# Hand-synchronised raw Bass kernel for a pre-LN attention plus binarised-FFN layer, pipelined across batches

A Trainium2 kernel in raw Bass, reviewed for correctness before it was run.

## The reference

~~~python
import numpy as np
import jax
import jax.numpy as jnp
def _softmax(x, axis=-1):
    return jax.nn.softmax(x, axis=axis)
def _gelu(x):
    return jax.nn.gelu(x, approximate=True)
def _silu(x):
    return jax.nn.silu(x)
def _sigmoid(x):
    return jax.nn.sigmoid(x)
def _layernorm(x, axis=-1, eps=1e-05):
    m = jnp.mean(x, axis=axis, keepdims=True)
    v = jnp.var(x, axis=axis, keepdims=True)
    return (x - m) / jnp.sqrt(v + eps)
def _scatter_add(tgt, idx, src, axis=0):
    return tgt.at[idx].add(src)
def _segment_sum(src, seg, n):
    return jax.ops.segment_sum(src, seg, n)
kernel_name = 'mk_seq_preln_d1_jaxref_r4_927b5d'
def setup_inputs(seed: int=0):
    np.random.seed(seed)
    _w = jnp.asarray
    def _L0_attn_setup():
        import jax, jax.numpy as jnp
        import numpy as np
        B, S, D = (4, 512, 256)
        def _gaussian_mask(seq_len, dtype):
            pos = jnp.arange(seq_len, dtype=dtype)
            center = seq_len / 2
            sigma = seq_len / 4
            m = jnp.exp(-0.5 * ((pos - center) / sigma) ** 2)
            return m[None, None, :]
        key = jax.random.key(seed)
        ks = jax.random.split(key, 9)
        sc = 1.0 / np.sqrt(D)
        return {'x': jax.random.normal(ks[0], (B, S, D), dtype=jnp.float32), 'Wq': jax.random.normal(ks[1], (D, D), dtype=jnp.float32) * sc, 'bq': jnp.zeros((D,), dtype=jnp.float32), 'Wk': jax.random.normal(ks[2], (D, D), dtype=jnp.float32) * sc, 'bk': jnp.zeros((D,), dtype=jnp.float32), 'Wv': jax.random.normal(ks[3], (D, D), dtype=jnp.float32) * sc, 'bv': jnp.zeros((D,), dtype=jnp.float32), 'Wo': jax.random.normal(ks[4], (D, D), dtype=jnp.float32) * sc, 'bo': jnp.zeros((D,), dtype=jnp.float32)}
    _L0_attn_in = _L0_attn_setup()
    def _L0_ffn_setup():
        import jax, jax.numpy as jnp
        import numpy as np
        def _binarize(w):
            alpha = jax.lax.stop_gradient(jnp.mean(jnp.abs(w), axis=1, keepdims=True))
            bw = alpha * jnp.sign(w)
            return w + jax.lax.stop_gradient(bw - w)
        key = jax.random.key(seed)
        k1, k2, k3, k4, k5 = jax.random.split(key, 5)
        D, H = (256, 1024)
        x = jax.random.normal(k1, (64, 196, D), dtype=jnp.float32)
        w1 = jax.random.normal(k2, (H, D), dtype=jnp.float32) * 0.02
        b1 = jax.random.normal(k3, (H,), dtype=jnp.float32) * 0.02
        w2 = jax.random.normal(k4, (D, H), dtype=jnp.float32) * 0.02
        b2 = jax.random.normal(k5, (D,), dtype=jnp.float32) * 0.02
        return {'x': x, 'w1': w1, 'b1': b1, 'w2': w2, 'b2': b2}
    _L0_ffn_in = _L0_ffn_setup()
    _d = {'L0_attn_x': _L0_attn_in['x'], 'L0_attn_Wq': _L0_attn_in['Wq'], 'L0_attn_bq': _L0_attn_in['bq'], 'L0_attn_Wk': _L0_attn_in['Wk'], 'L0_attn_bk': _L0_attn_in['bk'], 'L0_attn_Wv': _L0_attn_in['Wv'], 'L0_attn_bv': _L0_attn_in['bv'], 'L0_attn_Wo': _L0_attn_in['Wo'], 'L0_attn_bo': _L0_attn_in['bo'], 'L0_ffn_w1': _L0_ffn_in['w1'], 'L0_ffn_b1': _L0_ffn_in['b1'], 'L0_ffn_w2': _L0_ffn_in['w2'], 'L0_ffn_b2': _L0_ffn_in['b2']}
    _x0 = _d['L0_attn_x']
    _d['L0_attn_x'] = jax.random.normal(jax.random.fold_in(jax.random.key(seed), 1), (16, 1024, 256), dtype=_x0.dtype)
    del _x0
    return _d
def reference(L0_attn_x, L0_attn_Wq, L0_attn_bq, L0_attn_Wk, L0_attn_bk, L0_attn_Wv, L0_attn_bv, L0_attn_Wo, L0_attn_bo, L0_ffn_w1, L0_ffn_b1, L0_ffn_w2, L0_ffn_b2):
    def _L0_attn_ref(x, Wq, bq, Wk, bk, Wv, bv, Wo, bo):
        import jax, jax.numpy as jnp
        import numpy as np
        B, S, D = (4, 512, 256)
        def _gaussian_mask(seq_len, dtype):
            pos = jnp.arange(seq_len, dtype=dtype)
            center = seq_len / 2
            sigma = seq_len / 4
            m = jnp.exp(-0.5 * ((pos - center) / sigma) ** 2)
            return m[None, None, :]
        d = x.shape[-1]
        Q = x @ Wq.T + bq
        K = x @ Wk.T + bk
        V = x @ Wv.T + bv
        scores = jnp.einsum('bqd,bkd->bqk', Q, K) / jnp.sqrt(jnp.asarray(d, x.dtype))
        scores = scores * _gaussian_mask(x.shape[1], x.dtype)
        attn = jax.nn.softmax(scores, axis=-1)
        out = jnp.einsum('bqk,bkd->bqd', attn, V)
        return out @ Wo.T + bo
    def _L0_ffn_ref(x, w1, b1, w2, b2):
        import jax, jax.numpy as jnp
        import numpy as np
        def _binarize(w):
            alpha = jax.lax.stop_gradient(jnp.mean(jnp.abs(w), axis=1, keepdims=True))
            bw = alpha * jnp.sign(w)
            return w + jax.lax.stop_gradient(bw - w)
        bw1 = _binarize(w1)
        h = jnp.einsum('bsd,hd->bsh', x, bw1) + b1
        h = jax.nn.gelu(h, approximate=False)
        bw2 = _binarize(w2)
        out = jnp.einsum('bsh,dh->bsd', h, bw2) + b2
        return out
    x = L0_attn_x
    x = x + _L0_attn_ref(_layernorm(x, axis=-1), L0_attn_Wq, L0_attn_bq, L0_attn_Wk, L0_attn_bk, L0_attn_Wv, L0_attn_bv, L0_attn_Wo, L0_attn_bo)
    x = x + _L0_ffn_ref(_layernorm(x, axis=-1), L0_ffn_w1, L0_ffn_b1, L0_ffn_w2, L0_ffn_b2)
    return x
_drawn_inputs = setup_inputs
def setup_inputs(seed=0):
    import zlib
    import numpy as np
    out = dict(_drawn_inputs(seed))
    spreads = {'L0_attn_bq': (0.0, 0.8),
     'L0_attn_bk': (0.0, 2.0),
     'L0_attn_bv': (0.0, 0.1),
     'L0_attn_bo': (0.0, 0.1)}
    factors = {'L0_ffn_b1': 8.0, 'L0_ffn_b2': 2.948}
    for name, (base, spread) in spreads.items():
        noise = np.random.default_rng([zlib.crc32(name.encode()), seed]).standard_normal(out[name].shape)
        drawn = base * np.exp(spread * noise) if base else spread * noise
        out[name] = jnp.asarray(drawn.astype(out[name].dtype))
    for name, factor in factors.items():
        out[name] = (out[name] * factor).astype(out[name].dtype)
    return out
~~~

## The kernel

A first version; none has passed the check yet.

The kernel runs a whole pre-LN layer (attention, then an FFN with sign-binarised weights) for 16 sequences of 1024 tokens, with each engine's program written by hand and ordered by monotonic semaphores. The preamble folds Wq/Wk into one matrix M and Wv/Wo into one matrix N, absorbs the biases, and turns the FFN weights into transposed signs with separate alpha scales. Products run in float32r with a high and a low part for near-fp32 accuracy. The next batch's layer norm, queries, keys and values overlap the current batch's tail, and SBUF regions with disjoint lifetimes share addresses.

~~~python
from contextlib import ExitStack
import numpy as np
import concourse.bass as bass
from concourse import mybir
F32 = mybir.dt.float32
F32R = mybir.dt.float32r
ACT = mybir.ActivationFunctionType
ALU = mybir.AluOpType
AX_X = mybir.AxisListType.X
P = 128
HALF = 512
EPS = 1e-5
def gaussian_mask_row(seq, tiles):
    pos = np.arange(seq, dtype=np.float32)
    mask = np.exp(np.float32(-0.5) * ((pos - np.float32(seq / 2)) / np.float32(seq / 4)) ** 2)
    return np.ascontiguousarray(mask.astype(np.float32).reshape(P, tiles).T).reshape(-1)
def preln_attention_ffn(nc, x, Wq, bq, Wk, bk, Wv, bv, Wo, bo, w1, b1, w2, b2, mask, out):
    B, S, D = x.shape
    H = w1.shape[0]
    T = S // P
    C = D // P
    J = H // P
    N2 = S // HALF
    TH = T // N2
    PAIRS = B // 2
    QG = C * N2
    VG = T // 2
    SCALE = float(D) ** -0.5
    x_v = x.rearrange("b (p t) d -> b p t d", t=T)
    out_v = out.rearrange("b (p t) d -> b p t d", t=T)
    with ExitStack() as ctx:
        def sb(name, shape, dt=F32, stack=ctx):
            return stack.enter_context(nc.sbuf_tensor(name, shape, dt))
        def sem(name):
            return ctx.enter_context(nc.semaphore(name))
        ident = sb("ident", [P, P])
        ones = sb("ones", [P, P])
        mask_bc = sb("mask_bc", [P, S])
        bias_bc = sb("bias_bc", [P, D])
        b2_bc = sb("b2_bc", [P, D])
        alpha2_bc = sb("alpha2_bc", [P, D])
        alpha1 = sb("alpha1", [P, J])
        alpha2 = sb("alpha2", [P, C])
        cols = sb("cols", [P, J + 3 * C])
        ccol = sb("ccol", [P, C])
        wkt = sb("wkt", [P, C])
        Mh = sb("Mh", [P, C, D], F32R)
        Ml = sb("Ml", [P, C, D], F32R)
        Nh = sb("Nh", [P, C, D], F32R)
        Nl = sb("Nl", [P, C, D], F32R)
        sgn1 = sb("sgn1", [P, C, H], F32R)
        sgn2 = sb("sgn2", [P, J, D], F32R)
        xin = [sb(f"xin{s}", [P, T, D]) for s in range(2)]
        kh = sb("kh", [P, C, S], F32R)
        kl = sb("kl", [P, C, S], F32R)
        qh = sb("qh", [P, C, S], F32R)
        ql = sb("ql", [P, C, S], F32R)
        vh = sb("vh", [P, T, D], F32R)
        vl = sb("vl", [P, T, D], F32R)
        g = sb("g", [P, 2, S])
        ys = sb("ys", [P, 2, D])
        mhalf = sb("mhalf", [P, T])
        st1 = sb("st1", [P, T, 6])
        mv1 = sb("mv1", [P, T, 2])
        ve1 = sb("ve1", [P, T])
        rstd1 = sb("rstd1", [P, T])
        st2 = sb("st2", [P, T, 6])
        mv2 = sb("mv2", [P, T, 2])
        ve2 = sb("ve2", [P, T])
        rstd2 = sb("rstd2", [P, T])
        nmax = sb("nmax", [P, T])
        rsum = sb("rsum", [P, T])
        rinv = sb("rinv", [P, T])
        with ExitStack() as place:
            xn1 = sb("xn1", [P, T, D], F32, place)
            xn2 = sb("xn2", [P, T, D], F32, place)
        with ExitStack() as place:
            x2h = sb("x2h", [P, C, S], F32R, place)
            x2l = sb("x2l", [P, C, S], F32R, place)
            with ExitStack() as inner:
                xh = sb("xh", [P, C, S], F32R, inner)
                xl = sb("xl", [P, C, S], F32R, inner)
                kmf = sb("kmf", [P, C, S], F32, inner)
                prob = sb("prob", [P, 2, S], F32, inner)
                pth = sb("pth", [P, 2, S], F32R, inner)
                ptl = sb("ptl", [P, 2, S], F32R, inner)
            with ExitStack() as inner:
                sb("gap", [P, 3 * C * S], F32, inner)
                wq = sb("wq", [P, C, D], F32, inner)
                wk = sb("wk", [P, C, D], F32, inner)
                wv = sb("wv", [P, C, D], F32, inner)
                wo = sb("wo", [P, C, D], F32, inner)
                wkc = sb("wkc", [P, C, D], F32, inner)
                woT = sb("woT", [P, C, D], F32, inner)
                w1s = sb("w1s", [P, J, D], F32, inner)
                w2s = sb("w2s", [P, C, H], F32, inner)
                neg = sb("neg", [P, J, D], F32, inner)
                rows = sb("rows", [J + 3 * C, P], F32, inner)
                bvb = sb("bvb", [P, C, P], F32, inner)
                diag = sb("diag", [P, C, P], F32, inner)
            gh = sb("gh", [P, J, S], F32R, place)
            gl = sb("gl", [P, J, S], F32R, place)
        ps = ctx.enter_context(nc.psum_tensor("ps", [P, 8, HALF], F32))
        PT_BANK, OUT_BANK = 4, 6
        x_loaded = [sem(f"x_loaded{s}") for s in range(2)]
        wqk_loaded, wvo_loaded, wff_loaded, small_loaded = (
            sem(n) for n in ("wqk_loaded", "wvo_loaded", "wff_loaded", "small_loaded"))
        consts_set, cols_turned, prep_pe, prep_dve, prep_act = (
            sem(n) for n in ("consts_set", "cols_turned", "prep_pe", "prep_dve", "prep_act"))
        y_stored = sem("y_stored")
        stats1, aggr1, vareps1, rstd1_set, xn1_set, xbias_added = (
            sem(n) for n in ("stats1", "aggr1", "vareps1", "rstd1_set", "xn1_set", "xbias_added"))
        x_turned, xh_set, xl_set, km_set, kh_set, kl_set = (
            sem(n) for n in ("x_turned", "xh_set", "xl_set", "km_set", "kh_set", "kl_set"))
        q_summed, qh_set, ql_set, v_summed, vh_set, vl_set = (
            sem(n) for n in ("q_summed", "qh_set", "ql_set", "v_summed", "vh_set", "vl_set"))
        scored, max_set, exp_set, p_turned, pth_set, ptl_set, rinv_set, pv_summed, x1_set = (
            sem(n) for n in ("scored", "max_set", "exp_set", "p_turned", "pth_set", "ptl_set", "rinv_set",
                             "pv_summed", "x1_set"))
        stats2, aggr2, vareps2, rstd2_set, xn2_set, b2_added = (
            sem(n) for n in ("stats2", "aggr2", "vareps2", "rstd2_set", "xn2_set", "b2_added"))
        x2_turned, x2h_set, x2l_set, hidden, gelu_set, gh_set, gl_set = (
            sem(n) for n in ("x2_turned", "x2h_set", "x2l_set", "hidden", "gelu_set", "gh_set", "gl_set"))
        ffn_summed, ffn_scaled, y_set = (sem(n) for n in ("ffn_summed", "ffn_scaled", "y_set"))
        block = ctx.enter_context(nc.Block())
        def slot(s):
            return ps[:, 2 * s:2 * s + 2, :]
        def two(ap):
            return ap.rearrange("p (a n) -> p a n", a=2)
        def half(n):
            return slice(n * HALF, (n + 1) * HALF)
        def tile(t):
            return slice(t * P, (t + 1) * P)
        @block.sync
        def _(sp):
            sp.dma_start(xin[0][:], x_v[0]).then_inc(x_loaded[0], 16)
            sp.dma_start(w1s[:], w1.rearrange("(j p) d -> p j d", p=P)).then_inc(wff_loaded, 16)
            sp.dma_start(w2s[:], w2.rearrange("(c p) h -> p c h", p=P)).then_inc(wff_loaded, 16)
            sp.dma_start(xin[1][:], x_v[1]).then_inc(x_loaded[1], 16)
            def store_and_load(i, s, more):
                b = 2 * i + s
                for n in range(N2):
                    sp.wait_ge(y_set, T * b + TH * (n + 1))
                    sp.dma_start(out_v[b, :, n * TH:(n + 1) * TH, :],
                                 xin[s][:, n * TH:(n + 1) * TH, :]).then_inc(y_stored, 16)
                if more:
                    sp.wait_ge(y_stored, 16 * N2 * (b + 1))
                    sp.dma_start(xin[s][:], x_v[b + 2]).then_inc(x_loaded[s], 16)
            with sp.Fori(0, PAIRS - 1) as i:
                store_and_load(i, 0, True)
                store_and_load(i, 1, True)
            store_and_load(PAIRS - 1, 0, False)
            store_and_load(PAIRS - 1, 1, False)
            sp.wait_ge(y_stored, 16 * N2 * B)
        @block.gpsimd
        def _(pool):
            pool.memset(ident[:], 0.0).then_inc(consts_set, 1)
            pool.memset(ones[:], 1.0).then_inc(consts_set, 1)
            pool.memset(mhalf[:], -0.5).then_inc(consts_set, 1)
            pool.wait_ge(consts_set, 3)
            pool.affine_select(out=ident[:], in_=ident[:], compare_op=ALU.not_equal, fill=1.0, base=0,
                               pattern=[[-1, P]], channel_multiplier=1).then_inc(consts_set, 1)
            def rstd_attention(b):
                pool.wait_ge(aggr1, T * (b + 1))
                pool.tensor_scalar(ve1[:], mv1[:, :, 1], EPS, None, ALU.add).then_inc(vareps1, 1)
                pool.wait_ge(vareps1, b + 1)
                pool.tensor_tensor(rstd1[:], ve1[:], mhalf[:], ALU.pow).then_inc(rstd1_set, 1)
            def rstd_ffn(b, q):
                pool.wait_ge(aggr2, T * b + q + 1)
                pool.tensor_scalar(ve2[:, q:q + 1], mv2[:, q, 1:2], EPS, None, ALU.add).then_inc(vareps2, 1)
                pool.wait_ge(vareps2, T * b + q + 1)
                pool.tensor_tensor(rstd2[:, q:q + 1], ve2[:, q:q + 1], mhalf[:, q:q + 1],
                                   ALU.pow).then_inc(rstd2_set, 1)
            def split_keys(b):
                for n in range(N2):
                    pool.wait_ge(km_set, N2 * b + n + 1)
                    pool.tensor_copy(kh[:, :, half(n)], kmf[:, :, half(n)]).then_inc(kh_set, 1)
                    pool.wait_ge(kh_set, N2 * b + n + 1)
                    pool.tensor_tensor(kl[:, :, half(n)], kmf[:, :, half(n)],
                                       kh[:, :, half(n)].bitcast(F32), ALU.subtract).then_inc(kl_set, 1)
            def add_bias(b, s, t):
                if t == 0:
                    pool.wait_ge(xn1_set, T * (b + 1))
                pool.tensor_tensor(xin[s][:, t, :], xin[s][:, t, :], bias_bc[:], ALU.add).then_inc(xbias_added, 1)
            rstd_attention(0)
            split_keys(0)
            pool.wait_ge(prep_dve, 10)
            for t in range(T):
                add_bias(0, 0, t)
            def batch(i, s, more):
                b = 2 * i + s
                for q in range(TH):
                    rstd_ffn(b, q)
                if more:
                    rstd_attention(b + 1)
                for q in range(TH, T):
                    rstd_ffn(b, q)
                if more:
                    split_keys(b + 1)
                for j in range(J):
                    pool.wait_ge(gelu_set, J * b + j + 1)
                    pool.tensor_copy(gh[:, j, :], g[:, j % 2, :]).then_inc(gh_set, 1)
                    if j == 0:
                        pool.wait_ge(xn2_set, T * (b + 1))
                    pool.tensor_tensor(xin[s][:, j, :], xin[s][:, j, :], b2_bc[:], ALU.add).then_inc(b2_added, 1)
                for t in range(T):
                    if t == 0:
                        pool.wait_ge(b2_added, T * (b + 1))
                    pool.wait_ge(ffn_scaled, T * b + t + 1)
                    pool.tensor_tensor(xin[s][:, t, :], xin[s][:, t, :], ys[:, t % 2, :], ALU.add).then_inc(y_set, 1)
                    if more:
                        add_bias(b + 1, 1 - s, t)
            with pool.Fori(0, PAIRS - 1) as i:
                batch(i, 0, True)
                batch(i, 1, True)
            batch(PAIRS - 1, 0, True)
            batch(PAIRS - 1, 1, False)
        @block.scalar
        def _(act):
            act.dma_start(wq[:], Wq.rearrange("(c p) d -> p c d", p=P)).then_inc(wqk_loaded, 16)
            act.dma_start(wk[:], Wk.rearrange("(c p) d -> p c d", p=P)).then_inc(wqk_loaded, 16)
            act.dma_start(wv[:], Wv.rearrange("(c p) d -> p c d", p=P)).then_inc(wvo_loaded, 16)
            act.dma_start(wo[:], Wo.rearrange("(c p) d -> p c d", p=P)).then_inc(wvo_loaded, 16)
            act.dma_start(rows[0:J, :], b1.rearrange("(j p) -> j p", p=P)).then_inc(small_loaded, 16)
            for n, b_dram in enumerate((bq, bk, bv)):
                act.dma_start(rows[J + C * n:J + C * (n + 1), :],
                              b_dram.rearrange("(c p) -> c p", p=P)).then_inc(small_loaded, 16)
            act.dma_start(mask_bc[:], mask.partition_broadcast(P)).then_inc(small_loaded, 16)
            act.dma_start(bias_bc[:], bo.partition_broadcast(P)).then_inc(small_loaded, 16)
            act.dma_start(b2_bc[:], b2.partition_broadcast(P)).then_inc(small_loaded, 16)
            act.wait_ge(prep_pe, 1)
            act.activation(Mh[:].rearrange("p c d -> p (c d)"), ps[:, 0, :], ACT.Copy, scale=SCALE).then_inc(prep_act, 1)
            act.wait_ge(prep_pe, 4)
            act.activation(Nh[:].rearrange("p c d -> p (c d)"), ps[:, 3, :], ACT.Copy).then_inc(prep_act, 1)
            def hi_rows(b, n):
                act.wait_ge(x_turned, N2 * b + n + 1)
                act.activation(xh[:, :, half(n)], slot(n), ACT.Copy).then_inc(xh_set, 1)
            def hi_queries(b):
                for k in range(QG):
                    n, m = divmod(k, C)
                    act.wait_ge(q_summed, QG * b + k + 1)
                    act.activation(qh[:, m, half(n)], ps[:, PT_BANK + k, :], ACT.Identity,
                                   bias=ccol[:, m:m + 1]).then_inc(qh_set, 1)
            def hi_values(b):
                for k in range(VG):
                    act.wait_ge(v_summed, VG * b + k + 1)
                    act.activation(vh[:, 2 * k:2 * k + 2, :], two(ps[:, PT_BANK + k, :]), ACT.Copy).then_inc(vh_set, 1)
            act.wait_ge(prep_dve, 5)
            for n in range(N2):
                hi_rows(0, n)
            hi_queries(0)
            hi_values(0)
            def exponentials(b, q):
                act.wait_ge(max_set, T * b + q + 1)
                if q == 0:
                    act.wait_ge(ffn_summed, T * b)
                act.activation(two(prob[:, q % 2, :]), slot(q % 2), ACT.Exp, bias=nmax[:, q:q + 1],
                               accum_out=rsum[:, q:q + 1]).then_inc(exp_set, 1)
            def hi_probs(b, q):
                act.wait_ge(p_turned, T * b + q + 1)
                act.activation(two(pth[:, q % 2, :]), ps[:, PT_BANK:PT_BANK + 2, :], ACT.Copy).then_inc(pth_set, 1)
            def batch(i, s, more):
                b = 2 * i + s
                exponentials(b, 0)
                for q in range(T - 1):
                    hi_probs(b, q)
                    exponentials(b, q + 1)
                if more:
                    hi_rows(b + 1, 0)
                hi_probs(b, T - 1)
                if more:
                    hi_rows(b + 1, 1)
                    hi_queries(b + 1)
                for n in range(N2):
                    act.wait_ge(x2_turned, N2 * b + n + 1)
                    act.activation(x2h[:, :, half(n)], slot(n), ACT.Copy).then_inc(x2h_set, 1)
                if more:
                    hi_values(b + 1)
                for j in range(J):
                    act.wait_ge(hidden, J * b + j + 1)
                    if j >= 2:
                        act.wait_ge(gl_set, J * b + j - 1)
                    act.activation(two(g[:, j % 2, :]), slot(1 + j % 2), ACT.Gelu, bias=cols[:, j:j + 1],
                                   scale=alpha1[:, j:j + 1]).then_inc(gelu_set, 1)
            with act.Fori(0, PAIRS - 1) as i:
                batch(i, 0, True)
                batch(i, 1, True)
            batch(PAIRS - 1, 0, True)
            batch(PAIRS - 1, 1, False)
        @block.vector
        def _(dve):
            def stats_attention(b, s, loads, tiles):
                for t in tiles:
                    if t == 0:
                        dve.wait_ge(x_loaded[s], 16 * loads)
                    dve.bn_stats(st1[:, t, :], xin[s][:, t, :]).then_inc(stats1, 1)
            def aggregate_attention(b):
                for t in range(T):
                    dve.wait_ge(stats1, T * b + t + 1)
                    dve.bn_aggr(mv1[:, t, :], st1[:, t, :]).then_inc(aggr1, 1)
            def normalize_attention(b, s, tiles):
                for t in tiles:
                    if t == 0:
                        dve.wait_ge(rstd1_set, b + 1)
                    dve.tensor_scalar(xn1[:, t, :], xin[s][:, t, :], mv1[:, t, 0:1], rstd1[:, t:t + 1],
                                      ALU.subtract, ALU.mult).then_inc(xn1_set, 1)
            def lo_rows(b, n):
                dve.wait_ge(xh_set, N2 * b + n + 1)
                dve.tensor_tensor(xl[:, :, half(n)], slot(n), xh[:, :, half(n)].bitcast(F32),
                                  ALU.subtract).then_inc(xl_set, 1)
            def mask_keys(b, n):
                m = mask_bc[:, half(n)].unsqueeze(1).broadcast_to([P, C, HALF])
                dve.scalar_tensor_tensor(out=kmf[:, :, half(n)], in0=slot(n), scalar=1.0, in1=m,
                                         op0=ALU.add, op1=ALU.mult).then_inc(km_set, 1)
            def lo_queries(b):
                for k in range(QG):
                    n, m = divmod(k, C)
                    dve.wait_ge(qh_set, QG * b + k + 1)
                    dve.scalar_tensor_tensor(out=ql[:, m, half(n)], in0=ps[:, PT_BANK + k, :], scalar=ccol[:, m:m + 1],
                                             in1=qh[:, m, half(n)].bitcast(F32), op0=ALU.add,
                                             op1=ALU.subtract).then_inc(ql_set, 1)
            def lo_values(b):
                for k in range(VG):
                    dve.wait_ge(vh_set, VG * b + k + 1)
                    dve.tensor_tensor(vl[:, 2 * k:2 * k + 2, :], two(ps[:, PT_BANK + k, :]),
                                      vh[:, 2 * k:2 * k + 2, :].bitcast(F32), ALU.subtract).then_inc(vl_set, 1)
            def row_max(b, q):
                dve.wait_ge(scored, T * b + q + 1)
                dve.tensor_reduce(nmax[:, q:q + 1], slot(q % 2), mybir.AxisListType.XY, ALU.max,
                                  negate=True).then_inc(max_set, 1)
            def lo_probs(b, q):
                dve.wait_ge(pth_set, T * b + q + 1)
                dve.tensor_tensor(two(ptl[:, q % 2, :]), ps[:, PT_BANK:PT_BANK + 2, :],
                                  two(pth[:, q % 2, :].bitcast(F32)), ALU.subtract).then_inc(ptl_set, 1)
                dve.reciprocal(rinv[:, q:q + 1], rsum[:, q:q + 1]).then_inc(rinv_set, 1)
            def add_attention(b, s, q):
                dve.wait_ge(pv_summed, T * b + q + 1)
                dve.wait_ge(rinv_set, T * b + q + 1)
                dve.wait_ge(xbias_added, T * b + q + 1)
                dve.scalar_tensor_tensor(out=xin[s][:, q, :], in0=ps[:, OUT_BANK + q % 2, 0:D], scalar=rinv[:, q:q + 1],
                                         in1=xin[s][:, q, :], op0=ALU.mult, op1=ALU.add).then_inc(x1_set, 1)
                dve.wait_ge(x1_set, T * b + q + 1)
                dve.bn_stats(st2[:, q, :], xin[s][:, q, :]).then_inc(stats2, 1)
                dve.wait_ge(stats2, T * b + q + 1)
                dve.bn_aggr(mv2[:, q, :], st2[:, q, :]).then_inc(aggr2, 1)
            def normalize_ffn(b, s, q):
                dve.wait_ge(rstd2_set, T * b + q + 1)
                dve.tensor_scalar(xn2[:, q, :], xin[s][:, q, :], mv2[:, q, 0:1], rstd2[:, q:q + 1],
                                  ALU.subtract, ALU.mult).then_inc(xn2_set, 1)
            stats_attention(0, 0, 1, range(T))
            aggregate_attention(0)
            dve.wait_ge(wqk_loaded, 32)
            dve.tensor_reduce(wkt[:], wk[:], AX_X, ALU.add).then_inc(prep_dve, 1)
            dve.wait_ge(cols_turned, 1)
            dve.tensor_copy(cols[:], ps[:, 7, 0:J + 3 * C]).then_inc(prep_dve, 1)
            dve.wait_ge(prep_dve, 2)
            bq_c, bk_c, bv_c = (cols[:, J + C * n:J + C * (n + 1)] for n in range(3))
            dve.tensor_tensor(wkt[:], bk_c, wkt[:], ALU.subtract).then_inc(prep_dve, 1)
            dve.wait_ge(prep_dve, 3)
            for c in range(C):
                dve.scalar_tensor_tensor(out=wkc[:, c, :], in0=wkt[:, c:c + 1].broadcast_to([P, D]), scalar=1.0 / D,
                                         in1=wk[:, c, :], op0=ALU.mult, op1=ALU.add).then_inc(cols_turned, 1)
            for c in range(C):
                dve.tensor_scalar(bvb[:, c, :], ones[:], bv_c[:, c:c + 1], None, ALU.mult).then_inc(cols_turned, 1)
            normalize_attention(0, 0, range(T))
            dve.wait_ge(prep_pe, 3)
            dve.tensor_copy(woT[:].rearrange("p c d -> p (c d)"), ps[:, 2, :]).then_inc(prep_dve, 1)
            dve.tensor_scalar(ccol[:], ps[:, 1, 0:C], SCALE, None, ALU.mult).then_inc(prep_dve, 1)
            dve.wait_ge(prep_act, 1)
            dve.scalar_tensor_tensor(out=Ml[:].rearrange("p c d -> p (c d)"), in0=ps[:, 0, :], scalar=SCALE,
                                     in1=Mh[:].rearrange("p c d -> p (c d)").bitcast(F32), op0=ALU.mult,
                                     op1=ALU.subtract).then_inc(prep_dve, 1)
            dve.wait_ge(wff_loaded, 32)
            dve.tensor_reduce(alpha1[:], w1s[:], AX_X, ALU.add, apply_absolute_value=True).then_inc(prep_dve, 1)
            dve.tensor_reduce(alpha2[:], w2s[:], AX_X, ALU.add, apply_absolute_value=True).then_inc(prep_dve, 1)
            dve.wait_ge(prep_act, 2)
            dve.tensor_tensor(Nl[:].rearrange("p c d -> p (c d)"), ps[:, 3, :],
                              Nh[:].rearrange("p c d -> p (c d)").bitcast(F32), ALU.subtract).then_inc(prep_dve, 1)
            dve.wait_ge(prep_pe, 5)
            dve.wait_ge(small_loaded, 16 * 7)
            dve.tensor_tensor(bias_bc[:], ps[:, 4, 0:D], bias_bc[:], ALU.add).then_inc(prep_dve, 1)
            dve.tensor_scalar(alpha1[:], alpha1[:], 1.0 / D, None, ALU.mult).then_inc(prep_dve, 1)
            for c in range(C):
                dve.tensor_scalar(diag[:, c, :], ident[:], alpha2[:, c:c + 1], 1.0 / H, ALU.mult, ALU.mult).then_inc(prep_dve, 1)
            w2f, negf = w2s[:].rearrange("p c h -> p (c h)"), neg[:].rearrange("p j d -> p (j d)")
            w1f = w1s[:].rearrange("p j d -> p (j d)")
            dve.tensor_scalar(negf, w1f, 0.0, None, ALU.is_lt).then_inc(prep_dve, 1)
            dve.wait_ge(prep_dve, 14)
            dve.scalar_tensor_tensor(out=w1f, in0=w1f, scalar=0.0, in1=negf, op0=ALU.is_gt,
                                     op1=ALU.subtract).then_inc(prep_dve, 1)
            dve.wait_ge(prep_dve, 15)
            dve.tensor_scalar(negf, w2f, 0.0, None, ALU.is_lt).then_inc(prep_dve, 1)
            dve.wait_ge(prep_dve, 16)
            dve.scalar_tensor_tensor(out=w2f, in0=w2f, scalar=0.0, in1=negf, op0=ALU.is_gt,
                                     op1=ALU.subtract).then_inc(prep_dve, 1)
            dve.wait_ge(prep_pe, 6)
            dve.tensor_copy(alpha2_bc[:], ps[:, 4, D:2 * D]).then_inc(prep_dve, 1)
            for k in range(2 * C):
                dve.wait_ge(prep_pe, 7 + k)
                c, n = divmod(k, 2)
                dve.tensor_copy(sgn1[:, c, half(n)], ps[:, 4 + k, :]).then_inc(prep_dve, 1)
            for k in range(J // 2):
                dve.wait_ge(prep_pe, 7 + 2 * C + k)
                dve.tensor_copy(sgn2[:, 2 * k:2 * k + 2, :], two(ps[:, 4 + k, :])).then_inc(prep_dve, 1)
            for n in range(N2):
                lo_rows(0, n)
                mask_keys(0, n)
            lo_queries(0)
            lo_values(0)
            row_max(0, 0)
            def batch(i, s, more):
                b = 2 * i + s
                r, loads = 1 - s, i + 1 + s
                row_max(b, 1)
                lo_probs(b, 0)
                for q in range(T - 2):
                    row_max(b, q + 2)
                    lo_probs(b, q + 1)
                    if q >= 1:
                        normalize_ffn(b, s, q - 1)
                    if more:
                        if q in (2, 3, 4):
                            stats_attention(b + 1, r, loads, range(3 * (q - 2), min(3 * (q - 1), T)))
                        if q == 4:
                            aggregate_attention(b + 1)
                        if q == 5:
                            normalize_attention(b + 1, r, range(T))
                    add_attention(b, s, q)
                if more:
                    lo_rows(b + 1, 0)
                lo_probs(b, T - 1)
                normalize_ffn(b, s, T - 3)
                if more:
                    lo_rows(b + 1, 1)
                add_attention(b, s, T - 2)
                if more:
                    mask_keys(b + 1, 0)
                normalize_ffn(b, s, T - 2)
                add_attention(b, s, T - 1)
                if more:
                    mask_keys(b + 1, 1)
                normalize_ffn(b, s, T - 1)
                if more:
                    lo_queries(b + 1)
                for n in range(N2):
                    dve.wait_ge(x2h_set, N2 * b + n + 1)
                    if n == 0:
                        dve.wait_ge(x2_turned, N2 * (b + 1))
                    dve.tensor_tensor(x2l[:, :, half(n)], slot(n), x2h[:, :, half(n)].bitcast(F32),
                                      ALU.subtract).then_inc(x2l_set, 1)
                if more:
                    lo_values(b + 1)
                for j in range(J):
                    dve.wait_ge(gh_set, J * b + j + 1)
                    dve.tensor_tensor(gl[:, j, :], g[:, j % 2, :], gh[:, j, :].bitcast(F32),
                                      ALU.subtract).then_inc(gl_set, 1)
                if more:
                    row_max(b + 1, 0)
                for t in range(T):
                    dve.wait_ge(ffn_summed, T * b + t + 1)
                    if t >= 2:
                        dve.wait_ge(y_set, T * b + t - 1)
                    dve.tensor_tensor(ys[:, t % 2, :], ps[:, OUT_BANK + t % 2, 0:D], alpha2_bc[:],
                                      ALU.mult).then_inc(ffn_scaled, 1)
            with dve.Fori(0, PAIRS - 1) as i:
                batch(i, 0, True)
                batch(i, 1, True)
            batch(PAIRS - 1, 0, True)
            batch(PAIRS - 1, 1, False)
        @block.tensor
        def _(pe):
            def turn_rows(b, n):
                pe.wait_ge(xn1_set, T * b + TH * (n + 1))
                for t in range(TH):
                    for c in range(C):
                        last = pe.transpose(ps[:, 2 * n + c, tile(t)], xn1[:, TH * n + t, tile(c)], ident[:])
                last.then_inc(x_turned, 1)
            def queries(b, first):
                for k in range(QG):
                    n, m = divmod(k, C)
                    if m == 0:
                        pe.wait_ge(xl_set, N2 * b + n + 1)
                    if not first and k >= 2:
                        pe.wait_ge(x1_set, T * (b - 1) + T - 3 + k)
                    bank = ps[:, PT_BANK + k, :]
                    for c in range(C):
                        pe.matmul(bank, Mh[:, c, tile(m)], xh[:, c, half(n)], start=c == 0, stop=False)
                        pe.matmul(bank, Mh[:, c, tile(m)], xl[:, c, half(n)], start=False, stop=False)
                    for c in range(C):
                        last = pe.matmul(bank, Ml[:, c, tile(m)], xh[:, c, half(n)], start=False, stop=c == C - 1)
                    last.then_inc(q_summed, 1)
            def values(b):
                for k in range(VG):
                    pe.wait_ge(ql_set, QG * b + k + 1)
                    for t in range(2 * k, 2 * k + 2):
                        bank = ps[:, PT_BANK + k, (t % 2) * D:(t % 2 + 1) * D]
                        for c in range(C):
                            pe.matmul(bank, xh[:, c, tile(t)], Nh[:, c, :], start=c == 0, stop=False)
                            pe.matmul(bank, xh[:, c, tile(t)], Nl[:, c, :], start=False, stop=False)
                        for c in range(C):
                            last = pe.matmul(bank, xl[:, c, tile(t)], Nh[:, c, :], start=False, stop=c == C - 1)
                    last.then_inc(v_summed, 1)
            def scores(b, q):
                if q == 0:
                    pe.wait_ge(kl_set, N2 * (b + 1))
                    pe.wait_ge(ql_set, QG * (b + 1))
                for c in range(C):
                    for part, keys in ((qh, kh), (qh, kl), (ql, kh)):
                        for n in range(N2):
                            last = pe.matmul(ps[:, 2 * (q % 2) + n, :], part[:, c, tile(q)], keys[:, c, half(n)],
                                             start=c == 0 and part is qh and keys is kh,
                                             stop=c == C - 1 and part is ql)
                last.then_inc(scored, 1)
            def turn_probs(b, q):
                pe.wait_ge(exp_set, T * b + q + 1)
                if q >= 1:
                    pe.wait_ge(ptl_set, T * b + q)
                for t in range(T):
                    last = pe.transpose(ps[:, PT_BANK + t // TH, tile(t % TH)], prob[:, q % 2, tile(t)], ident[:])
                last.then_inc(p_turned, 1)
            def weigh_values(b, q):
                if q == 0:
                    pe.wait_ge(vl_set, VG * (b + 1))
                pe.wait_ge(ptl_set, T * b + q + 1)
                if q >= 2:
                    pe.wait_ge(x1_set, T * b + q - 1)
                bank = ps[:, OUT_BANK + q % 2, 0:D]
                for t in range(T):
                    pe.matmul(bank, pth[:, q % 2, tile(t)], vh[:, t, :], start=t == 0, stop=False)
                    pe.matmul(bank, pth[:, q % 2, tile(t)], vl[:, t, :], start=False, stop=False)
                for t in range(T):
                    last = pe.matmul(bank, ptl[:, q % 2, tile(t)], vh[:, t, :], start=False, stop=t == T - 1)
                last.then_inc(pv_summed, 1)
            pe.wait_ge(consts_set, 4)
            pe.wait_ge(small_loaded, 16 * 7)
            pe.transpose(ps[:, 7, 0:J + 3 * C], rows[:], ident[0:J + 3 * C, 0:J + 3 * C]).then_inc(cols_turned, 1)
            pe.wait_ge(wqk_loaded, 32)
            pe.wait_ge(cols_turned, 1 + 2 * C)
            for m in range(C):
                for c in range(C):
                    last = pe.matmul(ps[:, 0, m * D:(m + 1) * D], wq[:, c, tile(m)], wkc[:, c, :],
                                     start=c == 0, stop=c == C - 1)
            last.then_inc(prep_pe, 1)
            for m in range(C):
                for c in range(C):
                    last = pe.matmul(ps[:, 1, m:m + 1], wkc[:, c, tile(m)], cols[:, J + c:J + c + 1],
                                     start=c == 0, stop=c == C - 1)
            last.then_inc(prep_pe, 1)
            pe.wait_ge(wvo_loaded, 32)
            for e in range(C):
                for c in range(C):
                    last = pe.transpose(ps[:, 2, e * D + c * P:e * D + (c + 1) * P], wo[:, c, tile(e)], ident[:])
            last.then_inc(prep_pe, 1)
            pe.wait_ge(prep_dve, 4)
            for m in range(C):
                for e in range(C):
                    last = pe.matmul(ps[:, 3, m * D:(m + 1) * D], wv[:, e, tile(m)], woT[:, e, :],
                                     start=e == 0, stop=e == C - 1)
            last.then_inc(prep_pe, 1)
            for e in range(C):
                last = pe.matmul(ps[:, 4, 0:D], bvb[:, e, :], woT[:, e, :], start=e == 0, stop=e == C - 1)
            last.then_inc(prep_pe, 1)
            pe.wait_ge(prep_dve, 13)
            for c in range(C):
                last = pe.matmul(ps[:, 4, D + c * P:D + (c + 1) * P], ones[:], diag[:, c, :], start=True, stop=True)
            last.then_inc(prep_pe, 1)
            pe.wait_ge(prep_dve, 18)
            for k in range(2 * C):
                c, n = divmod(k, 2)
                for j in range(4):
                    last = pe.transpose(ps[:, 4 + k, tile(j)], w1s[:, 4 * n + j, tile(c)], ident[:])
                last.then_inc(prep_pe, 1)
            for k in range(J // 2):
                pe.wait_ge(prep_dve, 19 + k)
                for j in range(2):
                    for c in range(C):
                        last = pe.transpose(ps[:, 4 + k, j * D + c * P:j * D + (c + 1) * P],
                                            w2s[:, c, tile(2 * k + j)], ident[:])
                last.then_inc(prep_pe, 1)
            for n in range(N2):
                turn_rows(0, n)
            pe.wait_ge(prep_dve, 18 + 2 * C + J // 2)
            queries(0, True)
            values(0)
            scores(0, 0)
            def batch(i, s, more):
                b = 2 * i + s
                scores(b, 1)
                turn_probs(b, 0)
                for q in range(T - 2):
                    scores(b, q + 2)
                    turn_probs(b, q + 1)
                    weigh_values(b, q)
                if more:
                    turn_rows(b + 1, 0)
                turn_probs(b, T - 1)
                if more:
                    turn_rows(b + 1, 1)
                weigh_values(b, T - 2)
                weigh_values(b, T - 1)
                if more:
                    queries(b + 1, False)
                for n in range(N2):
                    pe.wait_ge(xn2_set, T * b + TH * (n + 1))
                    if more:
                        pe.wait_ge(km_set, N2 * (b + 1) + n + 1)
                    for t in range(TH):
                        for c in range(C):
                            last = pe.transpose(ps[:, 2 * n + c, tile(t)], xn2[:, TH * n + t, tile(c)], ident[:])
                    last.then_inc(x2_turned, 1)
                if more:
                    values(b + 1)
                for j in range(J):
                    if j == 0:
                        pe.wait_ge(x2l_set, N2 * (b + 1))
                    if j == 1 and more:
                        pe.wait_ge(vl_set, VG * (b + 1) + 2)
                    if j >= 2:
                        pe.wait_ge(gelu_set, J * b + j - 1)
                    for c in range(C):
                        for part in (x2h, x2l):
                            for n in range(N2):
                                last = pe.matmul(ps[:, 2 + 2 * (j % 2) + n, :], sgn1[:, c, tile(j)], part[:, c, half(n)],
                                                 start=c == 0 and part is x2h, stop=c == C - 1 and part is x2l)
                    last.then_inc(hidden, 1)
                if more:
                    scores(b + 1, 0)
                for t in range(T):
                    if t < 2 and more:
                        pe.wait_ge(vl_set, VG * (b + 1) + 3 + t)
                    if t >= 2:
                        pe.wait_ge(ffn_scaled, T * b + t - 1)
                    for j in range(J):
                        if t == 0:
                            pe.wait_ge(gl_set, J * b + j + 1)
                        pe.matmul(ps[:, OUT_BANK + t % 2, 0:D], gh[:, j, tile(t)], sgn2[:, j, :], start=j == 0, stop=False)
                        last = pe.matmul(ps[:, OUT_BANK + t % 2, 0:D], gl[:, j, tile(t)], sgn2[:, j, :],
                                         start=False, stop=j == J - 1)
                    last.then_inc(ffn_summed, 1)
            with pe.Fori(0, PAIRS - 1) as i:
                batch(i, 0, True)
                batch(i, 1, True)
            batch(PAIRS - 1, 0, True)
            batch(PAIRS - 1, 1, False)
_INS = ["L0_attn_x", "L0_attn_Wq", "L0_attn_bq", "L0_attn_Wk", "L0_attn_bk", "L0_attn_Wv", "L0_attn_bv",
        "L0_attn_Wo", "L0_attn_bo", "L0_ffn_w1", "L0_ffn_b1", "L0_ffn_w2", "L0_ffn_b2"]
def kernel(**inputs):
    import numpy as _np
    import concourse.bacc as _bacc
    from concourse import mybir as _mybir
    from concourse.bass_utils import run_bass_kernel_spmd as _run
    nc = _bacc.Bacc("TRN2", target_bir_lowering=False, num_devices=1)
    arrays, args = {}, []
    for name in _INS:
        a = _np.ascontiguousarray(inputs[name])
        arrays[f"in_{name}_dram"] = a
        args.append(nc.dram_tensor(f"in_{name}_dram", a.shape, _mybir.dt.from_np(a.dtype), kind="ExternalInput").ap())
    shape = tuple(inputs["L0_attn_x"].shape)
    mask = gaussian_mask_row(shape[1], shape[1] // P)
    arrays["mask_dram"] = mask
    args.append(nc.dram_tensor("mask_dram", mask.shape, _mybir.dt.from_np(mask.dtype), kind="ExternalInput").ap())
    args.append(nc.dram_tensor("out_dram", shape, F32, kind="ExternalOutput").ap())
    preln_attention_ffn(nc, *args)
    r = _run(nc, [arrays], core_ids=[0])
    return r.results[0]["out_dram"]
~~~

## The check

The check is the build for the chip, then a run in the instruction-level simulator with its race detector on. The run must end, and the outputs must be finite and agree with the reference within bounds. The ways it can end:

A. it passes
B. a data race: two accesses to the same memory (SBUF, PSUM or DRAM) that nothing orders, a PSUM bank conflict among them
C. a semaphore race: a wait that different increments can meet, or an increment or clear that is not ordered with a wait and can change what the wait sees
D. deadlock or hang: instructions wait on each other for ever, whether the build finds the cycle, the simulator stops, or the run times out
E. NaN or inf turns up in an output or on the way
F. wrong values: finite, but they differ from the reference by more than the check allows
G. a read of memory that was never written or still holds another tile's data, or an access out of bounds
H. the build refuses the kernel: no space, an operand or instruction that the hardware rules do not allow, or a check of the builder such as low-precision accumulation
I. the chip stops the program with an error

## The review, before the run

Sizes: T=8, C=2, J=8, N2=2, QG=VG=4, 16 batches (7 loop trips of two, plus two).

**Space.** Permanent tiles take about 109 KB per partition, x2h/x2l 16 KB and gh/gl 64 KB. That is about 187 KiB, which fits. PSUM is exactly 8 banks.

**Aliases.**
- x2h lies over xn1. ACT writes it only after `x2_turned`, which PE signals after `turn_rows(b+1)`.
- x2l lies over xn2. `dve.wait_ge(x2_turned, N2 * (b + 1))` guards it.
- gh lies over xh, xl, kmf and prob. PE's `values(b+1)` precedes `hidden`, and `exponentials` waits `ffn_summed` at T*b.
- Pool's kl read of kmf precedes its gh[4] write through gh_set(2), gl_set, gelu(4) and gelu_set.
- gl over pth/ptl is ordered through PE.

**PSUM banks.** ACT and DVE reads of one bank are chained each time (max_set then exp, pth_set then lo_probs, qh_set, vh_set, x2h_set).
- Queries on banks 6 and 7 wait x1_set at T*b+7 and T*b+8.
- Hidden j=1 waits for two vl increments; FFN t=0 and t=1 wait for the third and fourth.
- `weigh_values(b,0)` follows the last FFN reads because ptl_set comes later in DVE order.
- Successive groups in one bank finish before the next `start`.

**Counts.**
- `loads = i + 1 + s` is right for both slots and ends at 16*8.
- y_stored waits count all stores issued, up to 512. small_loaded is 7*16.
- prep_pe runs to 14 and prep_dve to 26. PE's waits at 4, 13, 18, 19+k and 26 match the listing.
- cols_turned is shared by PE and DVE, but DVE adds to it only after seeing PE's 1, and PE waits for all 5.

**Deadlock.** The batch tail was walked on all engines. Pool's `rstd_attention(b+1)` sits between rstd_ffn 3 and 4, and DVE aggregates at q=4, before it needs rstd2 for tile 4. No cycle was found.

**Values.** Keys are (xn+1)*mask, and wkc has (bk − Σwk)/D added per row, so Wkc(xn+1) = Wk·xn + bk when xn sums to zero. The mask is permuted to token p*8+t. Gelu takes alpha1 as scale and b1 as bias. The sign transposes line up with their column ranges. No uninitialised read was found.

**Same-engine order.** Program order on Vector does not make a result visible to a later Vector read; the Trainium skill's VectorE page measures stale reads without a semaphore. The code otherwise follows this strictly. `bn_aggr` waits stats1 even with several instructions between. `add_attention` waits rinv_set although the reciprocal ran an iteration earlier. Pool waits vareps1, kh_set and b2_added.

The preamble has an exception:
- prep_dve 7: `dve.tensor_reduce(alpha1[:], w1s[:], ...)`
- prep_dve 8: `dve.tensor_reduce(alpha2[:], w2s[:], ...)`
- prep_dve 11: `dve.tensor_scalar(alpha1[:], alpha1[:], 1.0 / D, ...)`
- prep_dve 12 and 13: `diag` reads `alpha2[:, c:c + 1]`

Between 8 and 11 DVE waits only on prep_act 2, prep_pe 5 and small_loaded. ACT reaches prep_act 2 from prep_pe 4. PE reaches 4 and 5 from `pe.wait_ge(prep_dve, 4)`. None of these chains contains prep_dve 7 or 8, and the next wait on prep_dve is 14, after the reads. So alpha1 is read and rewritten, and alpha2 is read, with no semaphore path from the writes.

Instructions 9 and 10 stand in between. The same skill page says one intervening Vector instruction removed the staleness on the chip, so the numbers would probably be right. A detector that orders only by semaphores would still report it. A `dve.wait_ge(prep_dve, 8)` before the alpha1 scaling would close it.

This alpha1/alpha2 stretch deserves the least trust. After it come `ALU.pow` on Pool and the float32r producer rules, which the code alone cannot settle.

Chances: A 0.29, B 0.53, C 0.03, D 0.03, E 0.01, F 0.04, G 0.02, H 0.04, I 0.01.

Forecast: B.

## The result

The version failed with a data race.

~~~text
RaceCondition: Single-core race (core 0)
READ(alpha1) without proper synchronization with prior op WRITE(alpha1) which is DVE instruction #35, but this READ is only synchronized with DVE instructions through #32.
Prior Instruction I-1063 : DVE TensorReduce wait:S[wff_loaded]>=32 out=[dt.float32@alpha1_set:[[8, 128], [1, 8]]] in=[dt.float32@w1s_set:[[2048, 128], [256, 8], [1, 256]]] op=AluOpType.add axis=AxisListType.X apply_absolute_value=True  update:S[prep_dve]++1
Current Instruction I-1070 : DVE TensorScalarPtr out=[dt.float32@alpha1_set:[[8, 128], [1, 8]]] in=[dt.float32@alpha1_set:[[8, 128], [1, 8]], 0.00390625] op0=AluOpType.mult reverse0=False op1=AluOpType.bypass reverse1=False apply_transpose=False is_tensor_scalar_addr=False is_scalar_tensor_tensor=False is_tensor_tensor_scan=False negate_second_output=False  update:S[prep_dve]++1
~~~

## The repair

A later version passed the same check. Against the failing version:

~~~diff
--- before.py
+++ after.py
@@ -60,6 +60,7 @@
         g = sb("g", [P, 2, S])
         ys = sb("ys", [P, 2, D])
         mhalf = sb("mhalf", [P, T])
+        eps = sb("eps", [P, T])
         st1 = sb("st1", [P, T, 6])
         mv1 = sb("mv1", [P, T, 2])
         ve1 = sb("ve1", [P, T])
@@ -157,24 +158,23 @@
             pool.memset(ident[:], 0.0).then_inc(consts_set, 1)
             pool.memset(ones[:], 1.0).then_inc(consts_set, 1)
             pool.memset(mhalf[:], -0.5).then_inc(consts_set, 1)
-            pool.wait_ge(consts_set, 3)
+            pool.memset(eps[:], EPS).then_inc(consts_set, 1)
+            pool.wait_ge(consts_set, 4)
             pool.affine_select(out=ident[:], in_=ident[:], compare_op=ALU.not_equal, fill=1.0, base=0,
                                pattern=[[-1, P]], channel_multiplier=1).then_inc(consts_set, 1)
             def rstd_attention(b):
                 pool.wait_ge(aggr1, T * (b + 1))
-                pool.tensor_scalar(ve1[:], mv1[:, :, 1], EPS, None, ALU.add).then_inc(vareps1, 1)
+                pool.tensor_tensor(ve1[:], mv1[:, :, 1], eps[:], ALU.add).then_inc(vareps1, 1)
                 pool.wait_ge(vareps1, b + 1)
                 pool.tensor_tensor(rstd1[:], ve1[:], mhalf[:], ALU.pow).then_inc(rstd1_set, 1)
             def rstd_ffn(b, q):
                 pool.wait_ge(aggr2, T * b + q + 1)
-                pool.tensor_scalar(ve2[:, q:q + 1], mv2[:, q, 1:2], EPS, None, ALU.add).then_inc(vareps2, 1)
+                pool.tensor_tensor(ve2[:, q:q + 1], mv2[:, q, 1:2], eps[:, q:q + 1], ALU.add).then_inc(vareps2, 1)
                 pool.wait_ge(vareps2, T * b + q + 1)
                 pool.tensor_tensor(rstd2[:, q:q + 1], ve2[:, q:q + 1], mhalf[:, q:q + 1],
                                    ALU.pow).then_inc(rstd2_set, 1)
             def split_keys(b):
                 for n in range(N2):
-                    pool.wait_ge(km_set, N2 * b + n + 1)
-                    pool.tensor_copy(kh[:, :, half(n)], kmf[:, :, half(n)]).then_inc(kh_set, 1)
                     pool.wait_ge(kh_set, N2 * b + n + 1)
                     pool.tensor_tensor(kl[:, :, half(n)], kmf[:, :, half(n)],
                                        kh[:, :, half(n)].bitcast(F32), ALU.subtract).then_inc(kl_set, 1)
@@ -198,11 +198,11 @@
                 if more:
                     split_keys(b + 1)
                 for j in range(J):
-                    pool.wait_ge(gelu_set, J * b + j + 1)
-                    pool.tensor_copy(gh[:, j, :], g[:, j % 2, :]).then_inc(gh_set, 1)
                     if j == 0:
                         pool.wait_ge(xn2_set, T * (b + 1))
+                    pool.wait_ge(gelu_set, J * b + j + 1)
                     pool.tensor_tensor(xin[s][:, j, :], xin[s][:, j, :], b2_bc[:], ALU.add).then_inc(b2_added, 1)
+                    pool.tensor_copy(gh[:, j, :], g[:, j % 2, :]).then_inc(gh_set, 1)
                 for t in range(T):
                     if t == 0:
                         pool.wait_ge(b2_added, T * (b + 1))
@@ -245,10 +245,15 @@
                 for k in range(VG):
                     act.wait_ge(v_summed, VG * b + k + 1)
                     act.activation(vh[:, 2 * k:2 * k + 2, :], two(ps[:, PT_BANK + k, :]), ACT.Copy).then_inc(vh_set, 1)
+            def hi_keys(b):
+                for n in range(N2):
+                    act.wait_ge(km_set, N2 * b + n + 1)
+                    act.activation(kh[:, :, half(n)], kmf[:, :, half(n)], ACT.Copy).then_inc(kh_set, 1)
             act.wait_ge(prep_dve, 5)
             for n in range(N2):
                 hi_rows(0, n)
             hi_queries(0)
+            hi_keys(0)
             hi_values(0)
             def exponentials(b, q):
                 act.wait_ge(max_set, T * b + q + 1)
@@ -271,6 +276,7 @@
                 if more:
                     hi_rows(b + 1, 1)
                     hi_queries(b + 1)
+                    hi_keys(b + 1)
                 for n in range(N2):
                     act.wait_ge(x2_turned, N2 * b + n + 1)
                     act.activation(x2h[:, :, half(n)], slot(n), ACT.Copy).then_inc(x2h_set, 1)
@@ -296,7 +302,6 @@
                     dve.bn_stats(st1[:, t, :], xin[s][:, t, :]).then_inc(stats1, 1)
             def aggregate_attention(b):
                 for t in range(T):
-                    dve.wait_ge(stats1, T * b + t + 1)
                     dve.bn_aggr(mv1[:, t, :], st1[:, t, :]).then_inc(aggr1, 1)
             def normalize_attention(b, s, tiles):
                 for t in tiles:
@@ -332,6 +337,7 @@
                 dve.wait_ge(pth_set, T * b + q + 1)
                 dve.tensor_tensor(two(ptl[:, q % 2, :]), ps[:, PT_BANK:PT_BANK + 2, :],
                                   two(pth[:, q % 2, :].bitcast(F32)), ALU.subtract).then_inc(ptl_set, 1)
+            def invert_sum(q):
                 dve.reciprocal(rinv[:, q:q + 1], rsum[:, q:q + 1]).then_inc(rinv_set, 1)
             def add_attention(b, s, q):
                 dve.wait_ge(pv_summed, T * b + q + 1)
@@ -342,12 +348,17 @@
                 dve.wait_ge(x1_set, T * b + q + 1)
                 dve.bn_stats(st2[:, q, :], xin[s][:, q, :]).then_inc(stats2, 1)
                 dve.wait_ge(stats2, T * b + q + 1)
+                if q < T - 1:
+                    invert_sum(q + 1)
+                else:
+                    normalize_ffn(b, s, q - 1)
                 dve.bn_aggr(mv2[:, q, :], st2[:, q, :]).then_inc(aggr2, 1)
             def normalize_ffn(b, s, q):
                 dve.wait_ge(rstd2_set, T * b + q + 1)
                 dve.tensor_scalar(xn2[:, q, :], xin[s][:, q, :], mv2[:, q, 0:1], rstd2[:, q:q + 1],
                                   ALU.subtract, ALU.mult).then_inc(xn2_set, 1)
             stats_attention(0, 0, 1, range(T))
+            dve.wait_ge(stats1, T)
             aggregate_attention(0)
             dve.wait_ge(wqk_loaded, 32)
             dve.tensor_reduce(wkt[:], wk[:], AX_X, ALU.add).then_inc(prep_dve, 1)
@@ -379,6 +390,7 @@
             dve.wait_ge(prep_pe, 5)
             dve.wait_ge(small_loaded, 16 * 7)
             dve.tensor_tensor(bias_bc[:], ps[:, 4, 0:D], bias_bc[:], ALU.add).then_inc(prep_dve, 1)
+            dve.wait_ge(prep_dve, 8)
             dve.tensor_scalar(alpha1[:], alpha1[:], 1.0 / D, None, ALU.mult).then_inc(prep_dve, 1)
             for c in range(C):
                 dve.tensor_scalar(diag[:, c, :], ident[:], alpha2[:, c:c + 1], 1.0 / H, ALU.mult, ALU.mult).then_inc(prep_dve, 1)
@@ -413,14 +425,17 @@
                 r, loads = 1 - s, i + 1 + s
                 row_max(b, 1)
                 lo_probs(b, 0)
+                invert_sum(0)
                 for q in range(T - 2):
+                    if q == 4 and more:
+                        dve.wait_ge(stats1, T * (b + 2))
                     row_max(b, q + 2)
                     lo_probs(b, q + 1)
                     if q >= 1:
                         normalize_ffn(b, s, q - 1)
                     if more:
-                        if q in (2, 3, 4):
-                            stats_attention(b + 1, r, loads, range(3 * (q - 2), min(3 * (q - 1), T)))
+                        if q in (2, 3):
+                            stats_attention(b + 1, r, loads, range(TH * (q - 2), TH * (q - 1)))
                         if q == 4:
                             aggregate_attention(b + 1)
                         if q == 5:
@@ -435,7 +450,6 @@
                 add_attention(b, s, T - 2)
                 if more:
                     mask_keys(b + 1, 0)
-                normalize_ffn(b, s, T - 2)
                 add_attention(b, s, T - 1)
                 if more:
                     mask_keys(b + 1, 1)
@@ -531,7 +545,7 @@
                 for t in range(T):
                     last = pe.matmul(bank, ptl[:, q % 2, tile(t)], vh[:, t, :], start=False, stop=t == T - 1)
                 last.then_inc(pv_summed, 1)
-            pe.wait_ge(consts_set, 4)
+            pe.wait_ge(consts_set, 5)
             pe.wait_ge(small_loaded, 16 * 7)
             pe.transpose(ps[:, 7, 0:J + 3 * C], rows[:], ident[0:J + 3 * C, 0:J + 3 * C]).then_inc(cols_turned, 1)
             pe.wait_ge(wqk_loaded, 32)
~~~

## Which parts matter

Each of these was run through the same check:

- only the part of the repair at lines 63 to 165 (from `st1 = sb("st1", [P, T, 6])`) of the failing version: failed with a data race ("RaceCondition: Single-core race (core 0) / READ(ident) without proper synchronization with prior op WRITE(ident) which is Pool instruction #10, but this READ is only synchronized with Pool instructions through #8. / Prior Instruction I-139 :  PL TensorScalarAffineSelect out=[dt.float32@ident_set:[[128, 128], [1, 128]]] in=[R[Pool_val_1065353216_140], dt.float32@ident_set:[[128, 128], [1, 128]]] base=0 pattern=[[-1, 128]] channel_multiplier=1 compare_op=AluOpType.not_equal fill_value=nan  update:S[consts_set]++1")
- only the part of the repair at lines 299 to 345 (from `dve.wait_ge(stats1, T * b + t + 1)`) of the failing version: failed with a data race ("RaceCondition: Single-core race (core 0) / READ(st1) without proper synchronization with prior op WRITE(st1) which is DVE instruction #1, but this READ is only synchronized with DVE instructions through #0. / Prior Instruction I-1013 : DVE BNStats wait:S[x_loaded0]>=16 out=[dt.float32@st1_set:[[48, 128], [1, 6]]] in=[dt.float32@xin0_set:[[2048, 128], [1, 256]]]  update:S[stats1]++1")
- only the part of the repair at lines 422 to 534 (from `if q in (2, 3, 4):`) of the failing version: deadlocked ("DeadlockException: Deadlock detected! / simulate(): machine quiescent with 23 timeline(s) still parked — deadlock: /   core 0 I-1040: parked on SemWait { wait: SyncWait { sync_type: semaphore, id: 107, ant_name: Some("cols_turned"), wait_mode: sem_ge_imm, wait_value: Some(1), wait_reg: None }, receive_overhead_ns: 7 }")
- the repair without its part at lines 170 to 206 (from `pool.tensor_scalar(ve2[:, q:q + 1], mv2[:, q, 1:2], EPS, None, ALU.add`) of the failing version: failed with a data race ("RaceCondition: Single-core race (core 0) / WRITE(kh) without proper synchronization with prior op READ(kh) which is Pool instruction #14, but this WRITE is only synchronized with Pool instructions through #12. / Prior Instruction I-149 :  PL TensorTensor wait:S[kh_set]>=1 out=[dt.float32r@kl_set:[[2048, 128], [1024, 2], [1, 512]]] in=[dt.float32@kmf_set:[[2048, 128], [1024, 2], [1, 512]], dt.float32@kh_set:[[2048, 128], [1024, 2], [1, 512]]] op=AluOpType.subtract  update:S[kl_set]++1")
- the repair without its part at lines 248 to 274 (from `act.wait_ge(prep_dve, 5)`) of the failing version: deadlocked ("DeadlockException: Deadlock detected! / simulate(): machine quiescent with 8 timeline(s) still parked — deadlock: /   core 0 I-1100: parked on SemWait { wait: SyncWait { sync_type: semaphore, id: 130, ant_name: Some("scored"), wait_mode: sem_ge_imm, wait_value: Some(1), wait_reg: None }, receive_overhead_ns: 7 }")
- the repair without its part at lines 351 to 417 (from `aggregate_attention(0)`) of the failing version: failed with a data race ("RaceCondition: Single-core race (core 0) / READ(st1) without proper synchronization with prior op WRITE(st1) which is DVE instruction #1, but this READ is only synchronized with DVE instructions through #0. / Prior Instruction I-1014 : DVE BNStats wait:S[x_loaded0]>=16 out=[dt.float32@st1_set:[[48, 128], [1, 6]]] in=[dt.float32@xin0_set:[[2048, 128], [1, 256]]]  update:S[stats1]++1")

## Why

**The fault.** Two Vector reductions in the preamble write the weight scales:

- `dve.tensor_reduce(alpha1[:], w1s[:], AX_X, ALU.add, apply_absolute_value=True)` raises `prep_dve` to 7.
- The same call for `alpha2` raises it to 8.

The Nl subtraction and the `bias_bc` addition follow. Then `dve.tensor_scalar(alpha1[:], alpha1[:], 1.0 / D, None, ALU.mult)` reads `alpha1` in place. Nothing between makes Vector wait for its own count 7.

**The numbers in the message.** The st1 message of a partial run calls the BNStats that carries the `x_loaded0` wait "DVE instruction #1", so the count starts at 1:

- 8 bn_stats are #1 to #8, and 8 bn_aggr are #9 to #16.
- The `wkt` sum, the `cols` copy and the `wkt` subtraction are #17 to #19.
- Two `wkc` and two `bvb` instructions are #20 to #23.
- 8 normalisations are #24 to #31.
- The `woT` copy is #32 (prep_dve 4), `ccol` is #33 and `Ml` is #34.
- The `alpha1` reduction is #35, and `alpha2` is #36.

"Only synchronized … through #32" is therefore the `woT` copy. Vector gets that order by a detour: `pe.wait_ge(prep_dve, 4)` precedes prep_pe 4 and 5. Vector waits on prep_pe 5, and on prep_act 2, which ACT raises after prep_pe 4. No path carries prep_dve 7. The scaling is #39, so the read lacks an order with #35.

**What removes it.** The added `dve.wait_ge(prep_dve, 8)` before the scaling. Count 8 arrives when #35 and #36 are both complete, so it orders the `alpha1` read and write, and also the `diag` reads of `alpha2[:, c:c + 1]`. By the code, those reads had the same gap in the failing version; the run stopped before reaching them. The wait is a real completion wait on the producers, so it cures the gap rather than silencing the check.

**What the runs of parts show.** No run adds or removes this line by itself. Two runs keep it and drop another part: one stops on `kh`, the other on `scored`. Both lie after the `alpha1` scaling in Vector's program, because `mask_keys(0, n)` and `row_max(0, 0)` come later. Neither reports `alpha1`.

The other failures come from splitting changes that belong together:

- The `eps` memset makes `affine_select` the fifth increment of `consts_set`. With `pe.wait_ge(consts_set, 4)` kept, the check reports a race on `ident`.
- With `pe.wait_ge(consts_set, 5)` but without the `eps` memset, Pool gives four increments. PE's wait stands before the transpose that raises `cols_turned` to 1. Vector's `dve.wait_ge(cols_turned, 1)` waits for that transpose, and PE never passes.
- Removing the wait inside `aggregate_attention` needs the new `dve.wait_ge(stats1, T)`, or `st1` races. The run without lines 351 to 417 also lacks the new `prep_dve` wait, but it stops at `st1` first, so it says nothing about `alpha1`.
- Without `hi_keys`, nothing raises `kh_set`. Pool's `kl` waits for it, PE's `scores` waits for `kl_set`, and Vector's `row_max` waits for `scored`.
- With both Pool's copy and `hi_keys`, two engines write `kh`, and the check reports a write of it that is not ordered after Pool's read of `kh` for `kl`.

These changes, and the moved `invert_sum`, `normalize_ffn` and `gh` lines, do not touch `alpha1`.

**Not settled.** The failing version plus only the new wait was not run. The evidence therefore shows no pass for that smallest repair, though no other fault in that code has been shown.

## On a chip

Probably no harm: the Trainium skill's VectorE page measured stale reads between two consecutive Vector instructions with no semaphore, and found that one instruction in between removed them. Here three instructions stand between the `alpha1` reduction and its scaling, and three between the `alpha2` reduction and the first `diag`. That is a measurement and not a guarantee of order, and no run on a chip is shown.

## The review in hindsight

The review was right in letter, tensor and lines. The deciding step was to take each wait between prep_dve 8 and 11 and ask which Vector count it carried back: "None of these chains contains prep_dve 7 or 8, and the next wait on prep_dve is 14, after the reads."

Its statement that PE reaches prep_pe 4 and 5 from `pe.wait_ge(prep_dve, 4)` is exactly the "through #32" of the message, since prep_dve 4 is Vector instruction #32.

It also kept two questions apart: whether the chip would give wrong numbers and whether the detector would object. The intervening instructions made wrong numbers unlikely, and the review did not let that argue the race away. Comparing the stretch with the rest of the kernel, where even `bn_aggr` waits on `stats1`, made the exception stand out.

The wait it proposed, `dve.wait_ge(prep_dve, 8)` before the scaling, is one of the lines the repair added. No real flaw appears in the parts that the runs touched.

## What to carry to other kernels

In hand-synchronised code, list for each engine but TensorE the reads of what that same engine wrote, and its writes over what it read or wrote, and find the wait that carries the increment of the earlier instruction or of a later compute instruction of that engine, or an explicit drain; a wait on another engine orders this engine's own earlier writes only as far back as that engine had itself waited, directly or through others. Look hardest at one-off preamble code, where one counter serves many steps and a wait can be missing between two of them. When an increment is added to a shared semaphore or moved to another engine, check every wait and every old producer in the same step: the partial runs here raced or deadlocked where that was not done.
